# Mixture-of-experts phase: double-buffered staging of the expert weights, with the high/low split interleaved into the first chunk

A Trainium2 kernel in raw Bass, reviewed for correctness before it was run.

## The reference

~~~python
import numpy as np
import jax
import jax.numpy as jnp
def _softmax(x, axis=-1):
    return jax.nn.softmax(x, axis=axis)
def _gelu(x):
    return jax.nn.gelu(x, approximate=True)
def _silu(x):
    return jax.nn.silu(x)
def _sigmoid(x):
    return jax.nn.sigmoid(x)
def _layernorm(x, axis=-1, eps=1e-05):
    m = jnp.mean(x, axis=axis, keepdims=True)
    v = jnp.var(x, axis=axis, keepdims=True)
    return (x - m) / jnp.sqrt(v + eps)
def _scatter_add(tgt, idx, src, axis=0):
    return tgt.at[idx].add(src)
def _segment_sum(src, seg, n):
    return jax.ops.segment_sum(src, seg, n)
kernel_name = 'mk_early_fusion_d1_tok_img1024_r4_4a9458'
def setup_inputs(seed: int=0):
    np.random.seed(seed)
    _w = jnp.asarray
    def _rec_inputs():
        import jax
        import jax.numpy as jnp
        _rk = jax.random.key(seed)
        x = -0.000222058 + 0.999998 * jax.random.normal(jax.random.fold_in(_rk, 1), (64, 3, 64, 64), jnp.float32)
        txt = 0.000354947 + 1.41246 * jax.random.normal(jax.random.fold_in(_rk, 2), (64, 128, 256), jnp.float32)
        return (x, txt)
    x, txt = _rec_inputs()
    def _L0_tok_setup():
        import jax, jax.numpy as jnp
        import numpy as np
        IMG, PS, C, OUT = (64, 16, 3, 256)
        NP = IMG // PS
        IN_FEAT = C * PS * PS
        key = jax.random.key(seed)
        k1, k2, k3, k4 = jax.random.split(key, 4)
        x = jax.random.normal(k1, (128, C, IMG, IMG), dtype=jnp.float32)
        W = jax.random.normal(k2, (OUT, IN_FEAT), dtype=jnp.float32) / np.sqrt(IN_FEAT)
        b = jax.random.normal(k3, (OUT,), dtype=jnp.float32) * 0.01
        pos_emb = jax.random.normal(k4, (NP * NP, OUT), dtype=jnp.float32)
        return {'x': x, 'W': W, 'b': b, 'pos_emb': pos_emb}
    _L0_tok_all = _L0_tok_setup()
    _L0_tok_in = {k: v for k, v in _L0_tok_all.items() if k in ('W', 'b', 'pos_emb')}
    del _L0_tok_all
    def _L0_attn_setup():
        import jax, jax.numpy as jnp
        import numpy as np
        B, N, D, H = (8, 256, 256, 16)
        HD = D // H
        SCALE = HD ** (-0.5)
        key = jax.random.key(seed)
        k1, k2, k3, k4, k5 = jax.random.split(key, 5)
        return {'x': jax.random.normal(k1, (B, N, D), dtype=jnp.float32), 'qkv_w': jax.random.normal(k2, (3 * D, D), dtype=jnp.float32) * 0.02, 'qkv_b': jax.random.normal(k3, (3 * D,), dtype=jnp.float32) * 0.02, 'fc_w': jax.random.normal(k4, (D, D), dtype=jnp.float32) * 0.02, 'fc_b': jax.random.normal(k5, (D,), dtype=jnp.float32) * 0.02}
    _L0_attn_all = _L0_attn_setup()
    _L0_attn_in = {k: v for k, v in _L0_attn_all.items() if k in ('qkv_w', 'qkv_b', 'fc_w', 'fc_b')}
    del _L0_attn_all
    def _L0_ffn_setup():
        import jax, jax.numpy as jnp
        import numpy as np
        B, T, C = (2, 512, 256)
        H, D = (16, 64)
        CR = 8
        R = C // CR
        ROPE = D // 2
        NOPE = D - ROPE
        E, K, I, S = (8, 2, 128, 1)
        THETA = 100000.0
        EPS = 1e-05
        def _rmsnorm(x, w):
            rms = jnp.sqrt(jnp.mean(x * x, axis=-1, keepdims=True) + EPS)
            return w * (x / rms)
        def _rope(xh):
            d = xh.shape[-1]
            t = jnp.arange(xh.shape[2], dtype=jnp.float32)
            freqs = 1.0 / THETA ** (jnp.arange(0, d, 2, dtype=jnp.float32) / d)
            ang = jnp.outer(t, freqs)
            cos, sin = (jnp.cos(ang), jnp.sin(ang))
            xr = xh.reshape(xh.shape[:-1] + (d // 2, 2))
            x0, x1 = (xr[..., 0], xr[..., 1])
            rot = jnp.stack([x0 * cos - x1 * sin, x0 * sin + x1 * cos], axis=-1)
            return rot.reshape(xh.shape)
        def _attention(x, Wq, Wkva, Wkvb, Wo):
            b, t, _ = x.shape
            q = (x @ Wq).reshape(b, t, H, D).transpose(0, 2, 1, 3)
            ckv = x @ Wkva
            kv_latent, k_rope = (ckv[:, :, :R], ckv[:, :, R:])
            kv = (kv_latent @ Wkvb).reshape(b, t, H, NOPE).transpose(0, 2, 1, 3)
            k_rope = jnp.broadcast_to(k_rope[:, None, :, :], (b, H, t, ROPE))
            q_nope, q_rope = (q[..., :NOPE], q[..., NOPE:])
            q = jnp.concatenate([q_nope, _rope(q_rope)], axis=-1)
            k = jnp.concatenate([kv, _rope(k_rope)], axis=-1)
            v = jnp.concatenate([kv, jnp.zeros_like(k_rope)], axis=-1)
            att = jnp.einsum('bhqd,bhkd->bhqk', q, k) / jnp.sqrt(jnp.float32(D))
            mask = jnp.tril(jnp.ones((t, t), dtype=bool))
            att = jnp.where(mask, att, jnp.float32(-jnp.inf))
            att = jax.nn.softmax(att, axis=-1)
            y = jnp.einsum('bhqk,bhkd->bhqd', att, v)
            y = y.transpose(0, 2, 1, 3).reshape(b, t, H * D)
            return y @ Wo
        def _experts(x_flat, Wg, Wu, Wd):
            g = jax.nn.silu(jnp.einsum('nc,eci->nei', x_flat, Wg))
            u = jnp.einsum('nc,eci->nei', x_flat, Wu)
            return jnp.einsum('nei,eic->nec', g * u, Wd)
        def _moe(x, Wgate, expert_bias, Wg, Wu, Wd, sWg, sWu, sWd):
            b, t, c = x.shape
            xf = x.reshape(-1, c)
            shared = jnp.mean(_experts(xf, sWg, sWu, sWd), axis=1)
            logits = xf @ Wgate + expert_bias
            probs = jax.nn.softmax(logits, axis=-1)
            topk_p, topk_i = jax.lax.top_k(probs, K)
            topk_p = topk_p / jnp.sum(topk_p, axis=-1, keepdims=True)
            comb = jnp.sum(jax.nn.one_hot(topk_i, E, dtype=xf.dtype) * topk_p[..., None], axis=1)
            routed = jnp.einsum('ne,nec->nc', comb, _experts(xf, Wg, Wu, Wd))
            return (shared + routed).reshape(b, t, c)
        key = jax.random.key(seed)
        ks = jax.random.split(key, 16)
        w = lambda k, shp: jax.random.normal(k, shp, dtype=jnp.float32) * 0.02
        return {'x': jax.random.normal(ks[0], (B, T, C), dtype=jnp.float32), 'w_ln1': jnp.ones((C,), jnp.float32), 'Wq': w(ks[1], (C, H * D)), 'Wkva': w(ks[2], (C, R + ROPE)), 'Wkvb': w(ks[3], (R, H * NOPE)), 'Wo': w(ks[4], (H * D, C)), 'w_ln2': jnp.ones((C,), jnp.float32), 'Wgate': w(ks[5], (C, E)), 'expert_bias': jnp.zeros((E,), jnp.float32), 'Wg': w(ks[6], (E, C, I)), 'Wu': w(ks[7], (E, C, I)), 'Wd': w(ks[8], (E, I, C)), 'sWg': w(ks[9], (S, C, I)), 'sWu': w(ks[10], (S, C, I)), 'sWd': w(ks[11], (S, I, C))}
    _L0_ffn_all = _L0_ffn_setup()
    _L0_ffn_in = {k: v for k, v in _L0_ffn_all.items() if k in ('w_ln1', 'Wq', 'Wkva', 'Wkvb', 'Wo', 'w_ln2', 'Wgate', 'expert_bias', 'Wg', 'Wu', 'Wd', 'sWg', 'sWu', 'sWd')}
    del _L0_ffn_all
    return {'x': x, 'txt': txt, 'L0_tok_W': _L0_tok_in['W'], 'L0_tok_b': _L0_tok_in['b'], 'L0_tok_pos_emb': _L0_tok_in['pos_emb'], 'L0_attn_qkv_w': _L0_attn_in['qkv_w'], 'L0_attn_qkv_b': _L0_attn_in['qkv_b'], 'L0_attn_fc_w': _L0_attn_in['fc_w'], 'L0_attn_fc_b': _L0_attn_in['fc_b'], 'L0_ffn_w_ln1': _L0_ffn_in['w_ln1'], 'L0_ffn_Wq': _L0_ffn_in['Wq'], 'L0_ffn_Wkva': _L0_ffn_in['Wkva'], 'L0_ffn_Wkvb': _L0_ffn_in['Wkvb'], 'L0_ffn_Wo': _L0_ffn_in['Wo'], 'L0_ffn_w_ln2': _L0_ffn_in['w_ln2'], 'L0_ffn_Wgate': _L0_ffn_in['Wgate'], 'L0_ffn_expert_bias': _L0_ffn_in['expert_bias'], 'L0_ffn_Wg': _L0_ffn_in['Wg'], 'L0_ffn_Wu': _L0_ffn_in['Wu'], 'L0_ffn_Wd': _L0_ffn_in['Wd'], 'L0_ffn_sWg': _L0_ffn_in['sWg'], 'L0_ffn_sWu': _L0_ffn_in['sWu'], 'L0_ffn_sWd': _L0_ffn_in['sWd']}
def reference(x, txt, L0_tok_W, L0_tok_b, L0_tok_pos_emb, L0_attn_qkv_w, L0_attn_qkv_b, L0_attn_fc_w, L0_attn_fc_b, L0_ffn_w_ln1, L0_ffn_Wq, L0_ffn_Wkva, L0_ffn_Wkvb, L0_ffn_Wo, L0_ffn_w_ln2, L0_ffn_Wgate, L0_ffn_expert_bias, L0_ffn_Wg, L0_ffn_Wu, L0_ffn_Wd, L0_ffn_sWg, L0_ffn_sWu, L0_ffn_sWd):
    import jax
    import jax.numpy as jnp
    def _L0_tok_ref(x, W, b, pos_emb):
        import jax, jax.numpy as jnp
        import numpy as np
        IMG, PS, C, OUT = (64, 16, 3, 256)
        NP = IMG // PS
        IN_FEAT = C * PS * PS
        B = x.shape[0]
        p = x.reshape(B, C, NP, PS, NP, PS).transpose(0, 1, 2, 4, 3, 5)
        p = p.transpose(0, 2, 3, 1, 4, 5)
        p = p.reshape(B, NP * NP, IN_FEAT)
        out = jnp.einsum('bnf,of->bno', p, W) + b + pos_emb
        return out
    def _L0_attn_ref(x, qkv_w, qkv_b, fc_w, fc_b):
        import jax, jax.numpy as jnp
        import numpy as np
        B, N, D, H = (8, 256, 256, 16)
        HD = D // H
        SCALE = HD ** (-0.5)
        b, n, d = x.shape
        qkv = (jnp.einsum('bnd,ed->bne', x, qkv_w) + qkv_b).reshape(b, n, H, 3 * HD)
        q, k, v = jnp.split(qkv, 3, axis=-1)
        q = q.transpose(0, 2, 1, 3)
        k = k.transpose(0, 2, 1, 3)
        v = v.transpose(0, 2, 1, 3)
        attn = jax.nn.softmax(jnp.einsum('bhqd,bhkd->bhqk', q, k) * SCALE, axis=-1)
        out = jnp.einsum('bhqk,bhkd->bhqd', attn, v)
        out = out.transpose(0, 2, 1, 3).reshape(b, n, d)
        return jnp.einsum('bnd,ed->bne', out, fc_w) + fc_b + x
    def _L0_ffn_ref(x, w_ln1, Wq, Wkva, Wkvb, Wo, w_ln2, Wgate, expert_bias, Wg, Wu, Wd, sWg, sWu, sWd):
        import jax, jax.numpy as jnp
        import numpy as np
        B, T, C = (2, 512, 256)
        H, D = (16, 64)
        CR = 8
        R = C // CR
        ROPE = D // 2
        NOPE = D - ROPE
        E, K, I, S = (8, 2, 128, 1)
        THETA = 100000.0
        EPS = 1e-05
        def _rmsnorm(x, w):
            rms = jnp.sqrt(jnp.mean(x * x, axis=-1, keepdims=True) + EPS)
            return w * (x / rms)
        def _rope(xh):
            d = xh.shape[-1]
            t = jnp.arange(xh.shape[2], dtype=jnp.float32)
            freqs = 1.0 / THETA ** (jnp.arange(0, d, 2, dtype=jnp.float32) / d)
            ang = jnp.outer(t, freqs)
            cos, sin = (jnp.cos(ang), jnp.sin(ang))
            xr = xh.reshape(xh.shape[:-1] + (d // 2, 2))
            x0, x1 = (xr[..., 0], xr[..., 1])
            rot = jnp.stack([x0 * cos - x1 * sin, x0 * sin + x1 * cos], axis=-1)
            return rot.reshape(xh.shape)
        def _attention(x, Wq, Wkva, Wkvb, Wo):
            b, t, _ = x.shape
            q = (x @ Wq).reshape(b, t, H, D).transpose(0, 2, 1, 3)
            ckv = x @ Wkva
            kv_latent, k_rope = (ckv[:, :, :R], ckv[:, :, R:])
            kv = (kv_latent @ Wkvb).reshape(b, t, H, NOPE).transpose(0, 2, 1, 3)
            k_rope = jnp.broadcast_to(k_rope[:, None, :, :], (b, H, t, ROPE))
            q_nope, q_rope = (q[..., :NOPE], q[..., NOPE:])
            q = jnp.concatenate([q_nope, _rope(q_rope)], axis=-1)
            k = jnp.concatenate([kv, _rope(k_rope)], axis=-1)
            v = jnp.concatenate([kv, jnp.zeros_like(k_rope)], axis=-1)
            att = jnp.einsum('bhqd,bhkd->bhqk', q, k) / jnp.sqrt(jnp.float32(D))
            mask = jnp.tril(jnp.ones((t, t), dtype=bool))
            att = jnp.where(mask, att, jnp.float32(-jnp.inf))
            att = jax.nn.softmax(att, axis=-1)
            y = jnp.einsum('bhqk,bhkd->bhqd', att, v)
            y = y.transpose(0, 2, 1, 3).reshape(b, t, H * D)
            return y @ Wo
        def _experts(x_flat, Wg, Wu, Wd):
            g = jax.nn.silu(jnp.einsum('nc,eci->nei', x_flat, Wg))
            u = jnp.einsum('nc,eci->nei', x_flat, Wu)
            return jnp.einsum('nei,eic->nec', g * u, Wd)
        def _moe(x, Wgate, expert_bias, Wg, Wu, Wd, sWg, sWu, sWd):
            b, t, c = x.shape
            xf = x.reshape(-1, c)
            shared = jnp.mean(_experts(xf, sWg, sWu, sWd), axis=1)
            logits = xf @ Wgate + expert_bias
            probs = jax.nn.softmax(logits, axis=-1)
            topk_p, topk_i = jax.lax.top_k(probs, K)
            topk_p = topk_p / jnp.sum(topk_p, axis=-1, keepdims=True)
            comb = jnp.sum(jax.nn.one_hot(topk_i, E, dtype=xf.dtype) * topk_p[..., None], axis=1)
            routed = jnp.einsum('ne,nec->nc', comb, _experts(xf, Wg, Wu, Wd))
            return (shared + routed).reshape(b, t, c)
        x = x + _attention(_rmsnorm(x, w_ln1), Wq, Wkva, Wkvb, Wo)
        residual = x
        xn = _rmsnorm(x, w_ln2)
        x_out = _moe(xn, Wgate, expert_bias, Wg, Wu, Wd, sWg, sWu, sWd)
        return residual + x_out
    h = _L0_tok_ref(x, L0_tok_W, L0_tok_b, L0_tok_pos_emb)
    h = jnp.concatenate([h, txt], axis=1)
    h = h + _L0_attn_ref(_layernorm(h, axis=-1), L0_attn_qkv_w, L0_attn_qkv_b, L0_attn_fc_w, L0_attn_fc_b)
    h = h + _L0_ffn_ref(_layernorm(h, axis=-1), L0_ffn_w_ln1, L0_ffn_Wq, L0_ffn_Wkva, L0_ffn_Wkvb, L0_ffn_Wo, L0_ffn_w_ln2, L0_ffn_Wgate, L0_ffn_expert_bias, L0_ffn_Wg, L0_ffn_Wu, L0_ffn_Wd, L0_ffn_sWg, L0_ffn_sWu, L0_ffn_sWd)
    return h
_drawn_inputs = setup_inputs
def setup_inputs(seed=0):
    import zlib
    import numpy as np
    out = dict(_drawn_inputs(seed))
    spreads = {'L0_ffn_w_ln1': (1.0, 0.6), 'L0_ffn_w_ln2': (1.0, 0.6), 'L0_ffn_expert_bias': (0.0, 0.8)}
    factors = {'L0_tok_b': 8.0,
     'L0_attn_qkv_w': 8.0,
     'L0_attn_qkv_b': 8.0,
     'L0_attn_fc_w': 8.0,
     'L0_attn_fc_b': 7.014,
     'L0_ffn_Wq': 8.0,
     'L0_ffn_Wkva': 8.0,
     'L0_ffn_Wkvb': 8.0,
     'L0_ffn_Wo': 8.0,
     'L0_ffn_Wgate': 8.0,
     'L0_ffn_Wg': 8.0,
     'L0_ffn_Wu': 8.0,
     'L0_ffn_Wd': 8.0,
     'L0_ffn_sWg': 8.0,
     'L0_ffn_sWu': 8.0,
     'L0_ffn_sWd': 8.0}
    for name, (base, spread) in spreads.items():
        noise = np.random.default_rng([zlib.crc32(name.encode()), seed]).standard_normal(out[name].shape)
        drawn = base * np.exp(spread * noise) if base else spread * noise
        out[name] = jnp.asarray(drawn.astype(out[name].dtype))
    for name, factor in factors.items():
        out[name] = (out[name] * factor).astype(out[name].dtype)
    return out
~~~

## The kernel before

This version passed the check below.

Parts that the change does not touch are left out, as marked.

~~~python
from contextlib import ExitStack
import numpy as np
import concourse.bass as bass
from concourse import mybir
F32 = mybir.dt.float32
F32R = mybir.dt.float32r
BF16 = mybir.dt.bfloat16
ALU = mybir.AluOpType
ACT = mybir.ActivationFunctionType
AX = mybir.AxisListType
P = 128
SEQS, IMG_TOK, TXT_TOK, D = 64, 16, 128, 256
T = IMG_TOK + TXT_TOK
DT = D // P
HEADS, GROUPS, HPG = 16, 4, 4
Q = 32
REM = T - P
PAD_T = P + Q
HD1 = D // HEADS
SPLIT = 6
PARTS = 3
FEAT = 768
KT_EMB = FEAT // P
EPS = 1e-5
NOPE = ROPE = LAT = 32
EXPERTS, ALL_E, TOPK, INNER = 8, 9, 2, 128
NEG = -1.0e30
CHUNK = 512
# ... lines 29 to 47 left out
def names(ctx, nc, prefix, words):
    return {w: ctx.enter_context(nc.semaphore(f"{prefix}_{w}")) for w in words.split()}
def embed_phase(nc, dram, embedded, seqs):
# ... lines 51 to 53 left out
    with ExitStack() as ctx:
        sb = lambda name, shape, dt=F32: ctx.enter_context(nc.sbuf_tensor(name, shape, dt))
# ... lines 56 to 59 left out
        out = [ctx.enter_context(nc.psum_tensor(f"e_out{t}", [P, width], F32)) for t in range(DT)]
# ... lines 61 to 92 left out
def attn1_phase(nc, dram, embedded, h1_scratch, seqs):
    with ExitStack() as ctx:
        sb = lambda name, shape, dt=F32: ctx.enter_context(nc.sbuf_tensor(name, shape, dt))
# ... lines 96 to 127 left out
        spill = [nc.dram_tensor(f"a_spill{i}", [PARTS, P, GROUPS * T], BF16).ap() for i in range(2)]
# ... lines 129 to 141 left out
        ps = ctx.enter_context(nc.psum_tensor("a_psum", [P, 8, 512], F32))
        sem = names(ctx, nc, "a", "weights const xload xs mean xc sq sqs var lnv rstd xn xnr res q qk c1 r1 c2 c3 spill0 spill1 spill2 stack "
                    "v vout vr vrout s max nm1 nm2 nmt nt st exp pv ou z lnz rz ot fc h1 store")
        EV = sem
# ... lines 146 to 155 left out
        LOADS = 9
        STACKS = 10
# ... lines 158 to 383 left out
        def add_squares(pool, n):
            pool.wait_ge(EV["sq"], n + 1)
            pool.tensor_tensor(sqs[:], sq[:, 0, :], sq[:, 1, :], ALU.add).then_inc(EV["sqs"], 1)
        def add_norm(pool, n, q):
            pool.wait_ge(EV["xn"], n + 1)
            need(pool, EV["h1"], n - 1)
            pool.tensor_tensor(res[q][:], x[q][:], xn[:], ALU.add).then_inc(EV["res"], 1)
        def rest_one(pool, n, which):
            pool.wait_ge(EV["c1"], 2 * n + which + 1)
            pool.tensor_tensor(rest[:, which], qk[:, which], parts[0][:, which], ALU.subtract).then_inc(EV["r1"], 1)
        def third_part(pool, n, which):
            pool.wait_ge(EV["c2"], 2 * n + which + 1)
            pool.tensor_tensor(parts[2][:, which], rest[:, which], parts[1][:, which], ALU.subtract).then_inc(EV["c3"], 1)
        def divide(pool, s):
            pool.wait_ge(EV["rz"], s + 1)
# ... lines 399 to 410 left out
        with nc.Block() as block:
            @block.sync
            def _(sp):
                for dst, name in ((wqk, "wqk"), (bqk, "bqk"), (wv, "wv"), (bv, "bv"), (fcw, "fcw"), (fcb, "fcb"),
                                  (rem_mask, "rem_mask"), (onehot_f, "onehot1"), (onehot_rem_f, "onehot1_rem"), (nt_rows, "nt_rows"), (ident_f, "ident")):
                    sp.dma_start(dst[:], dram[name]).then_inc(sem["weights"], 16)
                load_x(sp, 0, 0)
                load_x(sp, 1, 1)
# ... lines 419 to 430 left out
            def _(pe):
                pe.wait_ge(sem["weights"], 176)
                pe.wait_ge(sem["const"], 9)
                mean(pe, 0)
                var(pe, 0)
# ... lines 436 to 472 left out
            def _(dve):
                dve.memset(ones_avg[:], 1.0 / D).then_inc(sem["const"], 1)
                for i in range(2):
                    dve.memset(v_main[i][:, :, HD1:], 1.0).then_inc(sem["const"], 1)
                dve.memset(eps[:], EPS).then_inc(sem["const"], 1)
                dve.memset(waited[:], 0.0).then_inc(sem["store"], 16)
                for i in range(2):
                    dve.memset(stacks[i][:, 2 * HEADS * T:], 0.0)
                dve.memset(nt[Q:], 1.0)
                dve.memset(nt[0:Q], 0.0).then_inc(sem["const"], 1)
                dve.wait_ge(sem["weights"], 176)
                dve.tensor_copy(ident[:], ident_f[:]).then_inc(sem["const"], 1)
                dve.tensor_copy(onehot[:], onehot_f[:]).then_inc(sem["const"], 1)
                dve.tensor_scalar(bv_rem[:], bv[:], rem_mask[:, 0:1], None, ALU.mult).then_inc(sem["const"], 1)
                dve.wait_ge(sem["const"], 8)
                dve.tensor_copy(onehot_rem[:], onehot_rem_f[:]).then_inc(sem["const"], 1)
                centre(dve, 0, 0)
                normalise(dve, 0)
# ... lines 491 to 493 left out
                for i in range(2):
                    dve.memset(v_rem[i][:], 0.0).then_inc(sem["const"], 1)
                dve.wait_ge(sem["const"], 11)
                for i in range(2):
                    for j in heads:
                        r = slice(Q * j, Q * j + Q)
                        last = dve.tensor_copy(v_rem[i][r, :, Q * j + HD1:Q * j + Q],
                                               spread(spread(rem_mask[r, 0], 1, GROUPS), 2, HD1))
                last.then_inc(sem["const"], 1)
                v_rem_out(dve, 0, 0)
                centre(dve, 1, 1)
# ... lines 505 to 534 left out
            def _(act):
                act.preload_act_table_set("natural_log_exp_and_others")
                act.wait_ge(sem["const"], 9)
                square(act, 0)
                inv_std(act, 0)
# ... lines 540 to 594 left out
def attn2_phase(nc, dram, h1_scratch, x2_scratch, seqs):
    with ExitStack() as ctx:
        sb = lambda name, shape, dt=F32: ctx.enter_context(nc.sbuf_tensor(name, shape, dt))
        RT = HPG + 1
# ... lines 599 to 656 left out
        ps = ctx.enter_context(nc.psum_tensor("b_psum", [P, 8, 512], F32))
# ... lines 658 to 660 left out
        EV = sem
        members = range(HPG)
        def place(p, G, m, a, b):
            at = (HPG * G + m) * T
            return stacks[p][:, at + a:at + b]
        def places(p):
            return stacks[p][:, 0:HEADS * T].rearrange("p (h j) -> p h j", j=T)
        def load_x(sp, n, q):
# ... lines 669 to 680 left out
        def store_x2(sp, s, p):
            token = s * T
            need_all(sp, (EV["x2"], s + 1), (EV["store"], 16 * (s + 1)))
            sp.dma_start(x2_scratch[:, :, bass.ds(token, T)], x2[p][:]).then_inc(EV["store"], 16)
        def mean(pe, n):
            pe.wait_ge(EV["xs"], n + 1)
            need(pe, EV["nt"], n - 1)
            pe.matmul(ps[:, 6, 0:T], ones_avg[:], xs[:], start=True, stop=True).then_inc(EV["mean"], 1)
        def var(pe, n):
            pe.wait_ge(EV["sqs"], n + 1)
            pe.wait_ge(EV["xc"], n + 1)
            pe.matmul(ps[:, 6, 0:T], ones_avg[:], sqs[:], start=True, stop=True).then_inc(EV["var"], 1)
        def project_nope(pe, n):
            pe.wait_ge(EV["raw"], n + 1)
            for g in range(GROUPS):
                for k in range(DT):
# ... lines 697 to 791 left out
        def centre(dve, n, q):
            dve.wait_ge(EV["mean"], n + 1)
            need(dve, EV["x1"], n)
            dve.tensor_tensor(xc[:], x[q][:], spread(ps[:, 6, 0:T], 1, DT), ALU.subtract).then_inc(EV["xc"], 1)
        def rms_terms(dve, n):
            dve.wait_ge(EV["rstd"], n + 1)
            dve.tensor_tensor(norm_a[:], rstd[:], ps[:, 6, 0:T], ALU.mult).then_inc(EV["na"], 1)
            dve.wait_ge(EV["na"], n + 1)
            dve.tensor_tensor(norm_b[:], norm_a[:], rstd[:], ALU.mult).then_inc(EV["nb"], 1)
        def rms_norm(dve, n):
            dve.wait_ge(EV["ir"], n + 1)
            dve.tensor_tensor(both[:], rstd[:], inv_rms[:], ALU.mult).then_inc(EV["both"], 1)
            dve.wait_ge(EV["both"], n + 1)
            need(dve, EV["v"], n)
# ... lines 806 to 815 left out
        def turn(dve, n):
            dve.wait_ge(EV["raw"], n + 1)
            dve.memset(waited[:], 0.0)
            dve.stream_shuffle(swapped[:].rearrange("p a b -> p (a b)"), raw[:].rearrange("p a b -> p (a b)"),
# ... lines 820 to 836 left out
        def split_max(dve, s):
            dve.wait_ge(EV["max"], GROUPS * (s + 1))
            dve.tensor_copy(nmax_parts[:, 0, :], nmax[:]).then_inc(EV["nm1"], 1)
            dve.wait_ge(EV["nm1"], s + 1)
            dve.tensor_tensor(nmax_parts[:, 1, :], nmax[:], nmax_parts[:, 0, :], ALU.subtract).then_inc(EV["nm2"], 1)
        def weighed_out(dve, s, G):
            dve.wait_ge(EV["pv"], GROUPS * s + G + 1)
# ... lines 844 to 858 left out
        def square(act, n):
            act.wait_ge(EV["xc"], n + 1)
            act.activation(sq[:], xc[:], ACT.Square).then_inc(EV["sq"], 1)
        def inv_std(act, n):
            act.wait_ge(EV["var"], n + 1)
            act.activation(ln_var[:], ps[:, 6, 0:T], ACT.Ln, bias=eps[:]).then_inc(EV["lnv"], 1)
            act.wait_ge(EV["lnv"], n + 1)
            act.activation(rstd[:], ln_var[:], ACT.Exp, scale=-0.5).then_inc(EV["rstd"], 1)
        def inv_mean_square(act, n):
            act.wait_ge(EV["nb"], n + 1)
# ... lines 869 to 877 left out
        def rope_raw(act, n):
            act.wait_ge(EV["qr"], n + 1)
            act.activation(raw[:, 0:3, :], ps[:, 4, 0:3 * T].rearrange("p (g j) -> p g j", g=3), ACT.Copy)
            act.activation(raw[:, 3:5, :], ps[:, 5, 0:2 * T].rearrange("p (g j) -> p g j", g=2), ACT.Copy).then_inc(EV["raw"], 1)
        def rope_high(act, n, q):
            act.wait_ge(EV["rope"], n + 1)
            act.activation(roped_hi[q][:], roped[q][:], ACT.Copy).then_inc(EV["rhi"], 1)
        def max_rows(act, s):
            act.wait_ge(EV["nmt"], s + 1)
            act.activation(nt[:], ps[0:40, 6, 0:P], ACT.Copy).then_inc(EV["nt"], 1)
        def exps(act, s, G):
            act.wait_ge(EV["st"], GROUPS * s + G + 1)
# ... lines 890 to 906 left out
        def add_squares(pool, n):
            pool.wait_ge(EV["sq"], n + 1)
            pool.tensor_tensor(sqs[:], sq[:, 0, :], sq[:, 1, :], ALU.add).then_inc(EV["sqs"], 1)
        def layer_norm(pool, n, q):
            pool.wait_ge(EV["rstd"], n + 1)
            need(pool, EV["x2"], n - 1)
            pool.tensor_tensor(x1[q][:], xc[:], spread(rstd[:], 1, DT), ALU.mult).then_inc(EV["x1"], 1)
        def times_cos(pool, n):
            pool.wait_ge(EV["raw"], n + 1)
            pool.tensor_tensor(with_cos[:], raw[:], rope_cos[:], ALU.mult).then_inc(EV["cos"], 1)
        def rope_low(pool, n, q):
            pool.wait_ge(EV["rhi"], n + 1)
            pool.tensor_tensor(roped_lo[q][:], roped[q][:], roped_hi[q][:].bitcast(F32), ALU.subtract).then_inc(EV["rlo"], 1)
        def divide(pool, s):
            pool.wait_ge(EV["rz"], s + 1)
# ... lines 922 to 933 left out
        with nc.Block() as block:
            @block.sync
            def _(sp):
                for dst, name in ((wqn_t, "wqn_t"), (wkb_t, "wkb_t"), (wo_n, "wo_n"), (wq_rope, "wq_rope"), (wkva, "wkva"),
                                  (w_ln, "w_ln1"), (rope_cos, "rope_cos"), (rope_sin, "rope_sin"), (masks_f, "masks"),
                                  (ident_f, "ident"), (onehot_f, "onehot2")):
                    sp.dma_start(dst[:], dram[name]).then_inc(sem["weights"], 16)
                load_x(sp, 0, 0)
                load_x(sp, 1, 1)
# ... lines 943 to 954 left out
            def _(pe):
                pe.wait_ge(sem["weights"], 176)
                for j in range(HPG):
                    for t in range(DT):
# ... lines 959 to 967 left out
                pe.wait_ge(sem["absorbed"], 2)
                pe.wait_ge(sem["const"], 6)
                mean(pe, 0)
                var(pe, 0)
# ... lines 972 to 1008 left out
            def _(dve):
                dve.memset(ones_avg[:], 1.0 / D).then_inc(sem["const"], 1)
                dve.memset(ones[:], 1.0).then_inc(sem["const"], 1)
                dve.memset(eps[:], EPS)
                dve.memset(waited[:], 0.0).then_inc(sem["store"], 16)
                for i in range(2):
                    dve.memset(stacks[i][:, HEADS * T:].bitcast(F32), 0.0)
                dve.wait_ge(sem["weights"], 176)
                dve.tensor_copy(masks[:], masks_f[:]).then_inc(sem["const"], 1)
                dve.tensor_copy(ident[:], ident_f[:]).then_inc(sem["const"], 1)
                dve.tensor_copy(onehot[:], onehot_f[:]).then_inc(sem["const"], 2)
                dve.wait_ge(sem["absorb"], 1)
                for j in range(HPG):
# ... lines 1022 to 1065 left out
            def _(act):
                act.preload_act_table_set("natural_log_exp_and_others")
                act.wait_ge(sem["const"], 6)
                square(act, 0)
                inv_std(act, 0)
# ... lines 1071 to 1109 left out
                    n, m = s + 1, s + 2
                    if not first:
                        divide(pool, s - 1)
                    if has_norm:
                        add_tiles(pool, m, p)
                    if has_next:
                        times_cos(pool, n)
                        layer_norm(pool, n, 1 - p)
                        rope_low(pool, n, 1 - p)
                    if has_norm:
                        add_squares(pool, m)
                each_step(pool, step)
                divide(pool, seqs - 1)
def moe_phase(nc, dram, h1_scratch, x2_scratch, out_dram, tokens, width):
    chunks = tokens // width
    tiles = width // P
    with ExitStack() as ctx:
        sb = lambda name, shape, dt=F32: ctx.enter_context(nc.sbuf_tensor(name, shape, dt))
        raw_up = sb("m_raw_up", [P, DT, 2, INNER])
        raw_down = sb("m_raw_down", [P, D])
        up_parts = [sb(f"m_up{i}", [P, ALL_E, DT, 2, INNER], F32R) for i in range(2)]
        down_parts = [sb(f"m_down{i}", [P, ALL_E, D], F32R) for i in range(2)]
        w_gate = sb("m_w_gate", [P, DT, EXPERTS])
        gate_bias = sb("m_gate_bias", [P, EXPERTS])
        order = sb("m_order", [P, EXPERTS])
        w_ln = sb("m_w_ln", [P, DT])
        ident = sb("m_ident", [P, P])
        expert_rows_f = sb("m_expert_rows_f", [2 * EXPERTS, EXPERTS, P])
        expert_rows = sb("m_expert_rows", [2 * EXPERTS, EXPERTS, P], F32R)
        ones_avg = sb("m_ones_avg", [P, P])
        eps = sb("m_eps", [P, 1])
        x2 = [sb(f"m_x2{i}", [P, DT, width]) for i in range(2)]
        both = [sb(f"m_both{i}", [P, DT, width]) for i in range(2)]
        sq = sb("m_sq", [P, DT, width])
        sqs = sb("m_sqs", [P, width])
        ln_sq = sb("m_ln_sq", [P, width])
        rstd = sb("m_rstd", [P, width])
        xn = sb("m_xn", [P, DT, width])
        xn_parts = [[sb(f"m_xn{i}_{k}", [P, DT, width], F32R) for k in range(2)] for i in range(2)]
        small = lambda name, *shape: sb(f"m_{name}", [P, tiles, *shape])
        logit, is_top, rank, first = (small(w, EXPERTS) for w in ("logit", "is_top", "rank", "first"))
        others, is_second, rank2, second = (small(w, EXPERTS) for w in ("others", "is_second", "rank2", "second"))
        share1, share2, comb = (small(w, EXPERTS) for w in ("share1", "share2", "comb"))
        top, best, top2, best2 = (small(w) for w in ("top", "best", "top2", "best2"))
        diff, ratio, total, weight1, weight2 = (small(w) for w in ("diff", "ratio", "total", "weight1", "weight2"))
        comb_parts = sb("m_comb_parts", [P, tiles, 2, EXPERTS], F32R)
        comb_rows = [sb(f"m_comb_rows{i}", [2 * EXPERTS, width], F32R) for i in range(2)]
        silu = [sb(f"m_silu{i}", [P, width]) for i in range(2)]
        gated = sb("m_gated", [P, width])
        hidden = [sb(f"m_hidden{i}", [P, width]) for i in range(2)]
        hidden_parts = [[sb(f"m_hidden{i}_{k}", [P, width], F32R) for k in range(2)] for i in range(2)]
        out = [sb(f"m_out{i}", [P, DT, width]) for i in range(2)]
        y = [ctx.enter_context(nc.psum_tensor(f"m_y{t}", [P, 512], F32)) for t in range(DT)]
        gu = [[ctx.enter_context(nc.psum_tensor(f"m_gu{i}_{w}", [P, 512], F32)) for w in range(2)] for i in range(2)]
        share = ctx.enter_context(nc.psum_tensor("m_share", [P, 512], F32))
        misc = ctx.enter_context(nc.psum_tensor("m_misc", [P, 512], F32))
        sem = names(ctx, nc, "m", "weights raw split_hi split_lo const x2load h1load sq sqs mean lnsq rstd xn xnh xnl logits route diff ratio "
                    "combT rows gu share silu gated hidden hi lo down sum out store")
        ROUTE = 20
        places = range(ALL_E)
        def load_x2(sp, n, q):
            token = n * width
            need_all(sp, (sem["xn"], n - 1), (sem["sum"], n - 1), (sem["x2load"], 16 * n))
            sp.dma_start(x2[q][:], x2_scratch[:, :, bass.ds(token, width)]).then_inc(sem["x2load"], 16)
        def load_h1(sp, n, q):
            token = n * width
            need_all(sp, (sem["out"], n - 1), (sem["h1load"], 16 * n))
            sp.dma_start(both[q][:], h1_scratch[:, :, bass.ds(token, width)]).then_inc(sem["h1load"], 16)
        def store(sp, c, p):
            token = c * width
            need_all(sp, (sem["out"], c + 1), (sem["store"], 16 * (c + 1)))
            sp.dma_start(out_dram[:, :, bass.ds(token, width)], out[p][:]).then_inc(sem["store"], 16)
        def mean_square(pe, n):
            pe.wait_ge(sem["sqs"], n + 1)
            need(pe, sem["rows"], n)
            pe.matmul(misc[:, 0:width], ones_avg[:], sqs[:], start=True, stop=True).then_inc(sem["mean"], 1)
        def logits(pe, n):
            pe.wait_ge(sem["xn"], n + 1)
            pe.wait_ge(sem["lnsq"], n + 1)
            for i in range(tiles):
                for k in range(DT):
                    mm = pe.matmul(misc[:, i * EXPERTS:(i + 1) * EXPERTS], xn[:, k, i * P:(i + 1) * P], w_gate[:, k, :],
                                   start=(k == 0), stop=(k == DT - 1))
            mm.then_inc(sem["logits"], 1)
        def turn_shares(pe, n):
            pe.wait_ge(sem["route"], ROUTE * (n + 1))
# ... lines 1196 to 1199 left out
        def gate_up(pe, c, p, i):
            if i == 0:
                pe.wait_ge(sem["xnh"], c + 1)
                pe.wait_ge(sem["xnl"], c + 1)
            need(pe, sem["hidden"], ALL_E * c + i - 1)
            b = (p + i) % 2
# ... lines 1206 to 1211 left out
        def spread_share(pe, c, p, i):
            pe.wait_ge(sem["rows"], c + 1)
            need(pe, sem["hidden"], ALL_E * c + i)
            pe.matmul(share[:, 0:width], expert_rows[:, i - 1, :], comb_rows[p][:], start=True, stop=True).then_inc(sem["share"], 1)
        def down(pe, c, p, i):
            pe.wait_ge(sem["hi"], ALL_E * c + i + 1)
            if i == 0:
                need(pe, sem["out"], c)
            b = (p + i) % 2
            parts = ((0, 0), (1, 0), (0, 1))
            for j, (a, x) in enumerate(parts):
                if j == 2:
                    pe.wait_ge(sem["lo"], ALL_E * c + i + 1)
                for t in range(DT):
                    mm = pe.matmul(y[t][:, 0:width], down_parts[a][:, i, t * P:(t + 1) * P], hidden_parts[b][x][:],
                                   start=(i == 0 and j == 0), stop=(i == ALL_E - 1 and j == 2))
            mm.then_inc(sem["down"], 1)
        def normalise(dve, n, q):
            dve.wait_ge(sem["rstd"], n + 1)
            need(dve, sem["logits"], n)
            need(dve, sem["xnl"], n)
            for t in range(DT):
                last = dve.scalar_tensor_tensor(out=xn[:, t, :], in0=x2[q][:, t, :], scalar=w_ln[:, t:t + 1], in1=rstd[:],
                                                op0=ALU.mult, op1=ALU.mult)
            last.then_inc(sem["xn"], 1)
        def choose(dve, n):
            r = ROUTE * n
            route = sem["route"]
            dve.wait_ge(sem["logits"], n + 1)
            need(dve, sem["combT"], n)
            at = misc[:, 0:tiles * EXPERTS].rearrange("p (i e) -> p i e", e=EXPERTS)
            dve.tensor_tensor(logit[:], at, spread(gate_bias[:], 1, tiles), ALU.add).then_inc(route, 1)
            dve.wait_ge(route, r + 1)
            dve.tensor_reduce(top[:], logit[:], AX.X, ALU.max).then_inc(route, 1)
            dve.wait_ge(route, r + 2)
            dve.tensor_tensor(is_top[:], logit[:], spread(top[:], 2, EXPERTS), ALU.is_equal).then_inc(route, 1)
            dve.wait_ge(route, r + 3)
            dve.tensor_tensor(rank[:], is_top[:], spread(order[:], 1, tiles), ALU.mult).then_inc(route, 1)
            dve.wait_ge(route, r + 4)
            dve.tensor_reduce(best[:], rank[:], AX.X, ALU.max).then_inc(route, 1)
            dve.wait_ge(route, r + 5)
            dve.tensor_tensor(first[:], rank[:], spread(best[:], 2, EXPERTS), ALU.is_equal).then_inc(route, 1)
            dve.wait_ge(route, r + 6)
            dve.scalar_tensor_tensor(out=others[:], in0=first[:], scalar=NEG, in1=logit[:], op0=ALU.mult, op1=ALU.add).then_inc(route, 1)
            dve.wait_ge(route, r + 7)
            dve.tensor_reduce(top2[:], others[:], AX.X, ALU.max).then_inc(route, 1)
            dve.wait_ge(route, r + 8)
            dve.tensor_tensor(diff[:], top2[:], top[:], ALU.subtract).then_inc(sem["diff"], 1)
            dve.tensor_tensor(is_second[:], others[:], spread(top2[:], 2, EXPERTS), ALU.is_equal).then_inc(route, 1)
            dve.wait_ge(route, r + 9)
# ... lines 1262 to 1266 left out
        def shares(dve, n):
            r = ROUTE * n
            route = sem["route"]
            dve.wait_ge(sem["ratio"], n + 1)
            dve.tensor_scalar(total[:], ratio[:], 1.0, None, ALU.add).then_inc(route, 1)
            dve.wait_ge(route, r + 13)
            dve.reciprocal(weight1[:], total[:]).then_inc(route, 1)
            dve.wait_ge(route, r + 14)
            dve.tensor_tensor(weight2[:], ratio[:], weight1[:], ALU.mult).then_inc(route, 1)
            dve.tensor_tensor(share1[:], first[:], spread(weight1[:], 2, EXPERTS), ALU.mult).then_inc(route, 1)
            dve.wait_ge(route, r + 16)
# ... lines 1278 to 1282 left out
            dve.wait_ge(route, r + 19)
            dve.tensor_tensor(comb_parts[:, :, 1, :], comb[:], comb_parts[:, :, 0, :].bitcast(F32), ALU.subtract).then_inc(route, 1)
        def gate(dve, c, p, i):
            b = (p + i) % 2
            dve.wait_ge(sem["silu"], ALL_E * c + i + 1)
            need(dve, sem["lo"], ALL_E * c + i - 1)
            if i == 0:
# ... lines 1290 to 1295 left out
        def finish(dve, c, p):
            dve.wait_ge(sem["down"], ALL_E * (c + 1))
            dve.wait_ge(sem["sum"], c + 1)
            need(dve, sem["store"], 16 * (c + 1))
            for t in range(DT):
                last = dve.tensor_tensor(out[p][:, t, :], y[t][:, 0:width], both[p][:, t, :], ALU.add)
            last.then_inc(sem["out"], 1)
        def square(act, n, q):
            act.wait_ge(sem["x2load"], 16 * (n + 1))
            act.activation(sq[:], x2[q][:], ACT.Square).then_inc(sem["sq"], 1)
        def inv_rms(act, n):
            act.wait_ge(sem["mean"], n + 1)
            act.activation(ln_sq[:], misc[:, 0:width], ACT.Ln, bias=eps[:]).then_inc(sem["lnsq"], 1)
            act.wait_ge(sem["lnsq"], n + 1)
            act.activation(rstd[:], ln_sq[:], ACT.Exp, scale=-0.5).then_inc(sem["rstd"], 1)
        def norm_high(act, n, q):
            act.wait_ge(sem["xn"], n + 1)
            need(act, sem["gu"], ALL_E * (n - 1))
            act.activation(xn_parts[q][0][:], xn[:], ACT.Copy).then_inc(sem["xnh"], 1)
        def share_ratio(act, n):
            act.wait_ge(sem["diff"], n + 1)
            act.activation(ratio[:], diff[:], ACT.Exp).then_inc(sem["ratio"], 1)
        def share_rows(act, n, q):
            act.wait_ge(sem["combT"], n + 1)
            need(act, sem["share"], EXPERTS * (n - 1))
            act.activation(comb_rows[q][:], misc[0:2 * EXPERTS, 0:width], ACT.Copy).then_inc(sem["rows"], 1)
        def silu_gate(act, c, p, i):
            b = (p + i) % 2
            act.wait_ge(sem["gu"], ALL_E * c + i + 1)
            act.activation(silu[b][:], gu[b][0][:, 0:width], ACT.Silu).then_inc(sem["silu"], 1)
        def hidden_high(act, c, p, i):
            b = (p + i) % 2
            act.wait_ge(sem["hidden"], ALL_E * c + i + 1)
            need(act, sem["down"], ALL_E * c + i - 1)
            act.activation(hidden_parts[b][0][:], hidden[b][:], ACT.Copy).then_inc(sem["hi"], 1)
        def add_squares(pool, n):
            pool.wait_ge(sem["sq"], n + 1)
            pool.tensor_tensor(sqs[:], sq[:, 0, :], sq[:, 1, :], ALU.add).then_inc(sem["sqs"], 1)
        def norm_low(pool, n, q):
            pool.wait_ge(sem["xnh"], n + 1)
            pool.tensor_tensor(xn_parts[q][1][:], xn[:], xn_parts[q][0][:].bitcast(F32), ALU.subtract).then_inc(sem["xnl"], 1)
        def add_residuals(pool, n, q):
            pool.wait_ge(sem["h1load"], 16 * (n + 1))
            pool.tensor_tensor(both[q][:], both[q][:], x2[q][:], ALU.add).then_inc(sem["sum"], 1)
        def hidden_low(pool, c, p, i):
            b = (p + i) % 2
            pool.wait_ge(sem["hi"], ALL_E * c + i + 1)
            pool.tensor_tensor(hidden_parts[b][1][:], hidden[b][:], hidden_parts[b][0][:].bitcast(F32),
                               ALU.subtract).then_inc(sem["lo"], 1)
        def each_step(engine, step):
            step(0, 0, True, False)
            if chunks > 2:
                with engine.Fori(0, (chunks - 2) // 2) as i:
                    step(i * 2 + 1, 1, False, False)
                    step(i * 2 + 2, 0, False, False)
            step(chunks - 1, 1, False, True)
        LOADS = 16 * 6
        with nc.Block() as block:
            @block.sync
            def _(sp):
                for dst, name in ((w_gate, "w_gate"), (gate_bias, "gate_bias"), (order, "order"), (w_ln, "w_ln2"),
                                  (ident, "ident"), (expert_rows_f, "expert_rows")):
                    sp.dma_start(dst[:], dram[name]).then_inc(sem["weights"], 16)
                load_x2(sp, 0, 0)
                load_h1(sp, 0, 0)
                for i in places:
                    need(sp, sem["split_lo"], i)
                    sp.dma_start(raw_up[:], dram["up"][:, i]).then_inc(sem["raw"], 16)
                    sp.dma_start(raw_down[:], dram["down"][:, i]).then_inc(sem["raw"], 16)
                def step(c, p, is_first, is_last):
                    if not is_last:
                        load_x2(sp, c + 1, 1 - p)
                        load_h1(sp, c + 1, 1 - p)
                    if not is_first:
                        store(sp, c - 1, 1 - p)
                each_step(sp, step)
                store(sp, chunks - 1, 1)
                sp.wait_ge(sem["store"], 16 * (chunks + 1))
            @block.tensor
            def _(pe):
                pe.wait_ge(sem["const"], 3)
                pe.wait_ge(sem["weights"], LOADS)
                mean_square(pe, 0)
                logits(pe, 0)
                turn_shares(pe, 0)
                pe.wait_ge(sem["split_lo"], ALL_E)
                def step(c, p, is_first, is_last):
                    for i in places:
                        gate_up(pe, c, p, i)
                        if i > 0:
                            spread_share(pe, c, p, i)
                        if i >= 2:
                            down(pe, c, p, i - 2)
                        elif not is_first:
                            down(pe, c - 1, 1 - p, ALL_E - 2 + i)
                        if not is_last:
                            if i == 1:
                                mean_square(pe, c + 1)
                            if i == 4:
                                logits(pe, c + 1)
                            if i == 6:
                                turn_shares(pe, c + 1)
                each_step(pe, step)
                for i in (ALL_E - 2, ALL_E - 1):
                    down(pe, chunks - 1, 1, i)
            @block.vector
            def _(dve):
                dve.memset(ones_avg[:], 1.0 / D).then_inc(sem["const"], 1)
                dve.memset(eps[:], EPS).then_inc(sem["const"], 1)
                dve.memset(ratio[:], 0.0).then_inc(sem["store"], 16)
                dve.wait_ge(sem["weights"], LOADS)
                dve.tensor_copy(expert_rows[:], expert_rows_f[:]).then_inc(sem["const"], 1)
                normalise(dve, 0, 0)
                choose(dve, 0)
                shares(dve, 0)
                for i in places:
                    dve.wait_ge(sem["split_hi"], i + 1)
                    dve.tensor_tensor(up_parts[1][:, i], raw_up[:], up_parts[0][:, i].bitcast(F32), ALU.subtract)
                    dve.tensor_tensor(down_parts[1][:, i], raw_down[:], down_parts[0][:, i].bitcast(F32),
                                      ALU.subtract).then_inc(sem["split_lo"], 1)
                def step(c, p, is_first, is_last):
                    for i in places:
                        gate(dve, c, p, i)
                        if i == 1 and not is_first:
                            finish(dve, c - 1, 1 - p)
                        if not is_last:
                            if i == 2:
                                normalise(dve, c + 1, 1 - p)
                            if i == 4:
                                choose(dve, c + 1)
                            if i == 5:
                                shares(dve, c + 1)
                each_step(dve, step)
                finish(dve, chunks - 1, 1)
            @block.scalar
            def _(act):
                act.preload_act_table_set("natural_log_exp_and_others")
                act.wait_ge(sem["const"], 2)
                square(act, 0, 0)
                inv_rms(act, 0)
                norm_high(act, 0, 0)
                share_ratio(act, 0)
                for i in places:
                    act.wait_ge(sem["raw"], 32 * (i + 1))
                    act.activation(up_parts[0][:, i], raw_up[:], ACT.Copy)
                    act.activation(down_parts[0][:, i], raw_down[:], ACT.Copy).then_inc(sem["split_hi"], 1)
                share_rows(act, 0, 0)
                act.preload_act_table_set("silu_and_others")
                def step(c, p, is_first, is_last):
                    if not is_last:
                        square(act, c + 1, 1 - p)
                    for i in places:
                        silu_gate(act, c, p, i)
                        hidden_high(act, c, p, i)
                        if not is_last:
                            if i == 1:
                                act.preload_act_table_set("natural_log_exp_and_others")
                                inv_rms(act, c + 1)
                                act.preload_act_table_set("silu_and_others")
                            if i == 3:
                                norm_high(act, c + 1, 1 - p)
                            if i == 4:
                                act.preload_act_table_set("natural_log_exp_and_others")
                                share_ratio(act, c + 1)
                                act.preload_act_table_set("silu_and_others")
                            if i == 6:
                                share_rows(act, c + 1, 1 - p)
                each_step(act, step)
            @block.gpsimd
            def _(pool):
                add_squares(pool, 0)
                norm_low(pool, 0, 0)
                add_residuals(pool, 0, 0)
                def step(c, p, is_first, is_last):
                    if not is_last:
                        add_squares(pool, c + 1)
# ... lines 1472 to 1556 left out
def build(nc, dram, out, seqs):
    h1 = nc.dram_tensor("h1_scratch", [P, DT, seqs * T], F32).ap()
    x2 = nc.dram_tensor("x2_scratch", [P, DT, seqs * T], F32).ap()
    with nc.sbuf_tensor("embedded", [P, DT, seqs * IMG_TOK], F32) as embedded:
# ... lines 1561 to 1564 left out
def kernel(**inputs):
# ... lines 1566 to 1570 left out
    dram = {name: nc.dram_tensor(f"in_{name}", value.shape, F32, kind="ExternalInput").ap() for name, value in laid.items()}
    out = nc.dram_tensor("out", [P, DT, SEQS * T], F32, kind="ExternalOutput").ap()
# ... lines 1573 to 1577 left out
~~~

## The change

The expert weights are no longer all loaded and split into high and low float32r parts before the first chunk starts. Two staging buffers, each with its own load semaphore, let the next expert's DMA run while the current one is split. Experts 0 and 1 are split in the prologue among the routing work. Experts 2 to 8 are split inside the first step, two places ahead of the matmuls, and TensorE waits for one expert at a time.

~~~diff
--- before.py
+++ after.py
@@ -1124,10 +1124,10 @@
     chunks = tokens // width
     tiles = width // P
     with ExitStack() as ctx:
         sb = lambda name, shape, dt=F32: ctx.enter_context(nc.sbuf_tensor(name, shape, dt))
-        raw_up = sb("m_raw_up", [P, DT, 2, INNER])
-        raw_down = sb("m_raw_down", [P, D])
+        raw_up = [sb(f"m_raw_up{i}", [P, DT, 2, INNER]) for i in range(2)]
+        raw_down = [sb(f"m_raw_down{i}", [P, D]) for i in range(2)]
         up_parts = [sb(f"m_up{i}", [P, ALL_E, DT, 2, INNER], F32R) for i in range(2)]
         down_parts = [sb(f"m_down{i}", [P, ALL_E, D], F32R) for i in range(2)]
         w_gate = sb("m_w_gate", [P, DT, EXPERTS])
         gate_bias = sb("m_gate_bias", [P, EXPERTS])
@@ -1162,9 +1162,9 @@
         y = [ctx.enter_context(nc.psum_tensor(f"m_y{t}", [P, 512], F32)) for t in range(DT)]
         gu = [[ctx.enter_context(nc.psum_tensor(f"m_gu{i}_{w}", [P, 512], F32)) for w in range(2)] for i in range(2)]
         share = ctx.enter_context(nc.psum_tensor("m_share", [P, 512], F32))
         misc = ctx.enter_context(nc.psum_tensor("m_misc", [P, 512], F32))
-        sem = names(ctx, nc, "m", "weights raw split_hi split_lo const x2load h1load sq sqs mean lnsq rstd xn xnh xnl logits route diff ratio "
+        sem = names(ctx, nc, "m", "weights raw0 raw1 split_hi split_lo const x2load h1load sq sqs mean lnsq rstd xn xnh xnl logits route diff ratio "
                     "combT rows gu share silu gated hidden hi lo down sum out store")
         ROUTE = 20
         places = range(ALL_E)
         def load_x2(sp, n, q):
@@ -1233,8 +1233,13 @@
             for t in range(DT):
                 last = dve.scalar_tensor_tensor(out=xn[:, t, :], in0=x2[q][:, t, :], scalar=w_ln[:, t:t + 1], in1=rstd[:],
                                                 op0=ALU.mult, op1=ALU.mult)
             last.then_inc(sem["xn"], 1)
+        def weights_low(dve, i):
+            dve.wait_ge(sem["split_hi"], i + 1)
+            dve.tensor_tensor(up_parts[1][:, i], raw_up[i % 2][:], up_parts[0][:, i].bitcast(F32), ALU.subtract)
+            dve.tensor_tensor(down_parts[1][:, i], raw_down[i % 2][:], down_parts[0][:, i].bitcast(F32),
+                              ALU.subtract).then_inc(sem["split_lo"], 1)
         def choose(dve, n):
             r = ROUTE * n
             route = sem["route"]
             dve.wait_ge(sem["logits"], n + 1)
@@ -1311,8 +1316,12 @@
         def norm_high(act, n, q):
             act.wait_ge(sem["xn"], n + 1)
             need(act, sem["gu"], ALL_E * (n - 1))
             act.activation(xn_parts[q][0][:], xn[:], ACT.Copy).then_inc(sem["xnh"], 1)
+        def weights_high(act, i):
+            act.wait_ge(sem[f"raw{i % 2}"], 32 * (i // 2 + 1))
+            act.activation(up_parts[0][:, i], raw_up[i % 2][:], ACT.Copy)
+            act.activation(down_parts[0][:, i], raw_down[i % 2][:], ACT.Copy).then_inc(sem["split_hi"], 1)
         def share_ratio(act, n):
             act.wait_ge(sem["diff"], n + 1)
             act.activation(ratio[:], diff[:], ACT.Exp).then_inc(sem["ratio"], 1)
         def share_rows(act, n, q):
@@ -1356,13 +1365,14 @@
                 for dst, name in ((w_gate, "w_gate"), (gate_bias, "gate_bias"), (order, "order"), (w_ln, "w_ln2"),
                                   (ident, "ident"), (expert_rows_f, "expert_rows")):
                     sp.dma_start(dst[:], dram[name]).then_inc(sem["weights"], 16)
                 load_x2(sp, 0, 0)
-                load_h1(sp, 0, 0)
                 for i in places:
-                    need(sp, sem["split_lo"], i)
-                    sp.dma_start(raw_up[:], dram["up"][:, i]).then_inc(sem["raw"], 16)
-                    sp.dma_start(raw_down[:], dram["down"][:, i]).then_inc(sem["raw"], 16)
+                    need(sp, sem["split_lo"], i - 1)
+                    sp.dma_start(raw_up[i % 2][:], dram["up"][:, i]).then_inc(sem[f"raw{i % 2}"], 16)
+                    sp.dma_start(raw_down[i % 2][:], dram["down"][:, i]).then_inc(sem[f"raw{i % 2}"], 16)
+                    if i == 1:
+                        load_h1(sp, 0, 0)
                 def step(c, p, is_first, is_last):
                     if not is_last:
                         load_x2(sp, c + 1, 1 - p)
                         load_h1(sp, c + 1, 1 - p)
@@ -1377,11 +1387,12 @@
                 pe.wait_ge(sem["weights"], LOADS)
                 mean_square(pe, 0)
                 logits(pe, 0)
                 turn_shares(pe, 0)
-                pe.wait_ge(sem["split_lo"], ALL_E)
                 def step(c, p, is_first, is_last):
                     for i in places:
+                        if is_first:
+                            pe.wait_ge(sem["split_lo"], i + 1)
                         gate_up(pe, c, p, i)
                         if i > 0:
                             spread_share(pe, c, p, i)
                         if i >= 2:
@@ -1405,18 +1416,17 @@
                 dve.memset(ratio[:], 0.0).then_inc(sem["store"], 16)
                 dve.wait_ge(sem["weights"], LOADS)
                 dve.tensor_copy(expert_rows[:], expert_rows_f[:]).then_inc(sem["const"], 1)
                 normalise(dve, 0, 0)
+                weights_low(dve, 0)
                 choose(dve, 0)
                 shares(dve, 0)
-                for i in places:
-                    dve.wait_ge(sem["split_hi"], i + 1)
-                    dve.tensor_tensor(up_parts[1][:, i], raw_up[:], up_parts[0][:, i].bitcast(F32), ALU.subtract)
-                    dve.tensor_tensor(down_parts[1][:, i], raw_down[:], down_parts[0][:, i].bitcast(F32),
-                                      ALU.subtract).then_inc(sem["split_lo"], 1)
+                weights_low(dve, 1)
                 def step(c, p, is_first, is_last):
                     for i in places:
                         gate(dve, c, p, i)
+                        if is_first and i + 2 < ALL_E:
+                            weights_low(dve, i + 2)
                         if i == 1 and not is_first:
                             finish(dve, c - 1, 1 - p)
                         if not is_last:
                             if i == 2:
@@ -1433,19 +1443,19 @@
                 act.wait_ge(sem["const"], 2)
                 square(act, 0, 0)
                 inv_rms(act, 0)
                 norm_high(act, 0, 0)
+                weights_high(act, 0)
                 share_ratio(act, 0)
-                for i in places:
-                    act.wait_ge(sem["raw"], 32 * (i + 1))
-                    act.activation(up_parts[0][:, i], raw_up[:], ACT.Copy)
-                    act.activation(down_parts[0][:, i], raw_down[:], ACT.Copy).then_inc(sem["split_hi"], 1)
+                weights_high(act, 1)
                 share_rows(act, 0, 0)
                 act.preload_act_table_set("silu_and_others")
                 def step(c, p, is_first, is_last):
                     if not is_last:
                         square(act, c + 1, 1 - p)
                     for i in places:
+                        if is_first and i + 2 < ALL_E:
+                            weights_high(act, i + 2)
                         silu_gate(act, c, p, i)
                         hidden_high(act, c, p, i)
                         if not is_last:
                             if i == 1:
~~~

## The check

The check is the build for the chip, then a run in the instruction-level simulator with its race detector on. The run must end, and the outputs must be finite and agree with the reference within bounds. The ways it can end:

A. it passes
B. a data race: two accesses to the same memory (SBUF, PSUM or DRAM) that nothing orders, a PSUM bank conflict among them
C. a semaphore race: a wait that different increments can meet, or an increment or clear that is not ordered with a wait and can change what the wait sees
D. deadlock or hang: instructions wait on each other for ever, whether the build finds the cycle, the simulator stops, or the run times out
E. NaN or inf turns up in an output or on the way
F. wrong values: finite, but they differ from the reference by more than the check allows
G. a read of memory that was never written or still holds another tile's data, or an access out of bounds
H. the build refuses the kernel: no space, an operand or instruction that the hardware rules do not allow, or a check of the builder such as low-precision accumulation
I. the chip stops the program with an error

## The review, before the run

**Staging buffers.** SP writes `raw_up[i % 2]` and `raw_down[i % 2]`. ACT reads them in `weights_high`, then DVE in `weights_low`. Reuse is guarded by `need(sp, sem["split_lo"], i - 1)`, so load 2 waits for low split 0. That split follows `split_hi >= 1`, so both readers are done. Safe.

**Load semaphores.** `raw0` gains 32 for each even expert and `raw1` 32 for each odd one. The wait is `32 * (i // 2 + 1)`. Load i+2 is issued only after split i, so only the two DMAs of expert i can meet that wait. Safe.

**Split parts into TensorE.** In the first step `pe.wait_ge(sem["split_lo"], i + 1)` precedes `gate_up`. `down(i)` comes two places later, so it is covered too. ACT and DVE write other expert slices meanwhile, which are disjoint bytes. Safe.

**Space and banks.** The extra staging costs 3 KiB per partition on roughly 150 KiB at width 512. PSUM use is unchanged: y 2, gu 4, share 1, misc 1. One more semaphore is harmless.

**Numerics.** The same copies and subtractions run on the same slices. Nothing changes.

**Prologue order.**
- `weights_low(dve, 0)` needs `split_hi >= 1`. ACT gives it after `norm_high(0)`, which needs only `xn`, already produced by `normalise`.
- `choose`, `share_ratio`, `weights_high(1)`, `shares`, `weights_low(1)`, `turn_shares` and `share_rows` then follow without a cycle.
- After the prologue `split_hi` = 2 and `split_lo` = 2.
- The moved `load_h1(sp, 0, 0)` at `i == 1` precedes any blocking wait on SP. Safe.

**First step: the least trusted place.** The split now lies inside ACT's step, but SP still issues all nine weight loads before its own step.
- ACT enters `step(0, 0, True, False)` and first runs `square(act, c + 1, 1 - p)`. This waits `x2load >= 16 * (1 + 1)` = 32.
- `x2load` is incremented only by `load_x2`. `load_x2(sp, 0, 0)` brought it to 16. The other 16 must come from `load_x2(sp, c + 1, 1 - p)` in SP's step, after the `for i in places` loop.
- SP in that loop: i = 0 and 1 pass freely, i = 2 needs `split_lo >= 1`, and i = 3 needs 2. Both are met by the prologue. At i = 4 it needs `split_lo >= 3`.
- The third `split_lo` is `weights_low(dve, 2)`, after `gate(dve, 0, 0, 0)`. That gate waits for `silu >= 1`, and `weights_low(2)` waits for `split_hi >= 3`. ACT produces both after the `square` where it is waiting.

The cycle is therefore closed. ACT waits for SP's `load_x2` of chunk 1. SP waits for DVE's third low split. DVE waits for ACT's first silu and third high split. TensorE runs `gate_up` for experts 0 and 1, then stops with the rest. The waits are fixed numbers, so timing cannot rescue it.

The old order was sound because ACT split all nine experts before its step. SP could then finish its loop and reach `load_x2` of chunk 1. The new code would need that load before the loop blocks at i = 4, for example beside `load_h1(sp, 0, 0)`. Alternatively, `square` for chunk 1 could follow the last weight split that SP's loop needs, provided TensorE's `mean_square` moves later too.

**Anything earlier?** The earlier phases are unchanged, and the prologue shows no unordered access. The stop in chunk 0 should be the first failure.

Chances: A 2%, B 2%, C 1%, D 92%, E 0%, F 1%, G 1%, H 1%, I 0%.

Forecast: D

## The result

The version deadlocked.

~~~text
DeadlockException: Deadlock detected!
simulate(): machine quiescent with 35 timeline(s) still parked — deadlock:
  core 0 I-4696: parked on SemWait { wait: SyncWait { sync_type: semaphore, id: 207, ant_name: Some("m_split_lo"), wait_mode: sem_ge_imm, wait_value: Some(3), wait_reg: None }, receive_overhead_ns: 0 }
  core 0 I-4857: parked on DeviceAcquire { device: Engine { engine: PE, component: WAIT_STAGE }, role: OTHER, parts: DeviceParts { mask: 65535, mode: 0 } }
  core 0 I-4857: parked on SemWait { wait: SyncWait { sync_type: semaphore, id: 229, ant_name: Some("m_hidden"), wait_mode: sem_ge_imm, wait_value: Some(1), wait_reg: None }, receive_overhead_ns: 29 }
  core 0 I-4859: parked on DeviceAcquire { device: Engine { engine: PE, component: WAIT_STAGE }, role: OTHER, parts: DeviceParts { mask: 65535, mode: 0 } }
  core 0 I-5877: parked on SemWait { wait: SyncWait { sync_type: semaphore, id: 227, ant_name: Some("m_silu"), wait_mode: sem_ge_imm, wait_value: Some(1), wait_reg: None }, receive_overhead_ns: 7 }
  core 0 I-5879: parked on DeviceAcquire { device: Engine { engine: DVE, component: WAIT_STAGE }, role: OTHER, parts: DeviceParts { mask: 65535, mode: 0 } }
  core 0 I-5880: parked on DeviceAcquire { device: Engine { engine: DVE, component: WAIT_STAGE }, role: OTHER, parts: DeviceParts { mask: 65535, mode: 0 } }
  core 0 I-5882: parked on DeviceAcquire { device: Engine { engine: DVE, component: WAIT_STAGE }, role: OTHER, parts: DeviceParts { mask: 65535, mode: 0 } }
  core 0 I-5884: parked on DeviceAcquire { device: Engine { engine: DVE, component: WAIT_STAGE }, role: OTHER, parts: DeviceParts { mask: 65535, mode: 0 } }
  core 0 I-6454: parked on SemWait { wait: SyncWait { sync_type: semaphore, id: 209, ant_name: Some("m_x2load"), wait_mode: sem_ge_imm, wait_value: Some(32), wait_reg: None }, receive_overhead_ns: 8 }
  core 0 I-6456: parked on DeviceAcquire { device: Engine { engine: Activation, component: WAIT_STAGE }, role: OTHER, parts: DeviceParts { mask: 65535, mode: 0 } }
  core 0 I-6457: parked on DeviceAcquire { device: Engine { engine: Activation, component: WAIT_STAGE }, role: OTHER, parts: DeviceParts { mask: 65535, mode: 0 } }
  core 0 I-6459: parked on DeviceAcquire { device: Engine { engine: Activation, component: WAIT_STAGE }, role: OTHER, parts: DeviceParts { mask: 65535, mode: 0 } }
  core 0 I-6461: parked on DeviceAcquire { device: Engine { engine: Activation, component: WAIT_STAGE }, role: OTHER, parts: DeviceParts { mask: 65535, mode: 0 } }
[cut]
~~~

## The repair

A later version passed the same check. Against the failing version:

~~~diff
--- before.py
+++ after.py
@@ -1366,20 +1366,22 @@
                                   (ident, "ident"), (expert_rows_f, "expert_rows")):
                     sp.dma_start(dst[:], dram[name]).then_inc(sem["weights"], 16)
                 load_x2(sp, 0, 0)
                 for i in places:
                     need(sp, sem["split_lo"], i - 1)
                     sp.dma_start(raw_up[i % 2][:], dram["up"][:, i]).then_inc(sem[f"raw{i % 2}"], 16)
                     sp.dma_start(raw_down[i % 2][:], dram["down"][:, i]).then_inc(sem[f"raw{i % 2}"], 16)
                     if i == 1:
                         load_h1(sp, 0, 0)
+                        load_x2(sp, 1, 1)
+                        load_h1(sp, 1, 1)
                 def step(c, p, is_first, is_last):
-                    if not is_last:
+                    if not (is_first or is_last):
                         load_x2(sp, c + 1, 1 - p)
                         load_h1(sp, c + 1, 1 - p)
                     if not is_first:
                         store(sp, c - 1, 1 - p)
                 each_step(sp, step)
                 store(sp, chunks - 1, 1)
                 sp.wait_ge(sem["store"], 16 * (chunks + 1))
             @block.tensor
             def _(pe):
~~~

## Why

**Place of each wait in code order**

- **SP** runs its whole `for i in places` loop before its `step`. The loop holds `need(sp, sem["split_lo"], i - 1)`. The only load of chunk 1 that raises `x2load`, `load_x2(sp, c + 1, 1 - p)`, is inside `step`, so it comes after all nine weight loads.
- **ACT** finishes its prologue, which contains `weights_high(act, 0)` and `weights_high(act, 1)`. It then enters `step(0, 0, True, False)`. The first statement there is `square(act, c + 1, 1 - p)`, and only after it come `weights_high(act, i + 2)` and `silu_gate(act, c, p, i)`.
- **DVE** finishes `weights_low(dve, 0)` and `weights_low(dve, 1)`. In its step `gate(dve, c, p, i)` comes before `weights_low(dve, i + 2)`.

**The numbers**

- `x2load` stands at 16 after `load_x2(sp, 0, 0)`. ACT's `square` for chunk 1 waits `16 * (n + 1)` = 32. The message shows this as `m_x2load` with `wait_value: Some(32)`.
- SP passes i = 2 and 3, because the prologue brings `split_lo` to 2. At i = 4 it needs 3. The message shows `m_split_lo` with `wait_value: Some(3)`.
- The third `split_lo` comes from `weights_low(dve, 2)`, which stands after `gate` of place 0. That gate waits for `silu` 1, printed as `m_silu` with `Some(1)`. The first silu and the third `split_hi` both lie behind ACT's `square`.

So ACT waits for SP's load of chunk 1, SP for DVE's third low split, and DVE for ACT's first silu.

TensorE is a victim and not a link. It issues `gate_up` for places 0 and 1. It then stops in `spread_share` of place 1, whose `need(pe, sem["hidden"], ALL_E * c + i)` asks for 1. That fits the parked `m_hidden` wait of 1. TensorE therefore has not reached its own `split_lo` wait of 3 at place 2, so the printed one is taken to be SP's.

The version before the change did not close this ring. There ACT and DVE split all nine experts before their steps, with no need of chunk 1, so SP could finish its loop.

**The repair**

`load_x2(sp, 1, 1)` now stands under `if i == 1`, before any wait in the loop that can block. Its own waits reduce to `x2load` reaching 16, which the load of chunk 0 satisfies. `square` for chunk 1 then gets its 32, ACT goes on to the third high split and the first silu, and DVE reaches `weights_low(dve, 2)`. This removes the edge from ACT to the end of SP's loop, so it is a cure and does not merely silence the check.

`if not (is_first or is_last):` is the necessary companion. Without it the first step would load chunk 1 a second time. By the code, `x2load` would then be 16 ahead, and the wait for chunk 2 could pass before chunk 2 had landed (not run).

`load_h1(sp, 1, 1)` moves too, because that guard drops both loads from the first step. It feeds `add_residuals` and is not in the ring traced above. Whether it could have stayed behind the loop depends on where `add_residuals` stands in GpSimd's step, which is left out of the listing.

**What is not settled**

The list of parked timelines is cut, so GpSimd's place is not shown. The helper `need` is left out of the listing, though the printed values agree with the reading above. The report also does not explain why I-4857 is listed twice.

## On a chip

A chip would hang in the same way: the waits are fixed semaphore values and no timing supplies the missing increment. This rests on the code and on the Trainium skill's page "Debugging Trainium Hangs", which names an unsatisfiable set of semaphore waits as a usual cause of kernel hangs; no chip run is shown.

## The review in hindsight

The review found the fault and chose the right letter. The deciding step was to ask who supplies the second 16 of `x2load`: "The other 16 must come from `load_x2(sp, c + 1, 1 - p)` in SP's step, after the `for i in places` loop." Working the loop to "At i = 4 it needs `split_lo >= 3`" then closed the ring with the same three values that the tool printed. Its first suggested fix, a load beside `load_h1(sp, 0, 0)`, is where the repair put it.

The second suggestion is flawed. It would move `square` for chunk 1 after the last split that SP's loop needs, "provided TensorE's `mean_square` moves later too". SP's last wait is `split_lo` 7, which is expert 6, split by ACT and DVE at place 4. Yet ACT runs `inv_rms(act, c + 1)` at place 1 and DVE runs `normalise(dve, c + 1, 1 - p)` at place 2. Both depend on that square, so ACT would stop at place 1. Those calls would have to move as well, and so would `add_squares(pool, c + 1)`, which stands first in GpSimd's step and waits for that square (not run).

## What to carry to other kernels

When prologue work is moved into a pipelined step, list for each engine what now stands in front of it in program order, including prefetch work for the next chunk. Then check the queue that feeds the work: a load issued after a loop of waits cannot serve an engine that must run before those waits are met. Put numbers on the first trip: the semaphore values reached by the prologue, plus whatever the step can add before its first stall, show which trip of the feeding loop blocks. When a load is hoisted, also remove the original, so that the semaphore counts of later trips still hold.
